# A change to a kernel

A Trainium2 kernel in raw Bass. Each change is traced through the code before it is run; then its result is given, and at the end why.

## The inputs

From the reference program:

~~~python
kernel_name = 'mk_recurrent_d1_jaxref_r8_1de646'
_drawn_inputs = setup_inputs
def setup_inputs(seed: int=0):
    np.random.seed(seed)
    _w = jnp.asarray
    def _L0_attn_setup():
        import jax, jax.numpy as jnp
        import numpy as np
        import math
        B, S, D, H = (4, 256, 128, 16)
        DK = D // H
        key = jax.random.key(seed)
        ks = jax.random.split(key, 5)
        scale = 1.0 / math.sqrt(D)
        return {'x': jax.random.normal(ks[0], (B, S, D), dtype=jnp.float32), 'Wv': jax.random.normal(ks[1], (D, D), dtype=jnp.float32) * scale, 'bv': jax.random.normal(ks[2], (D,), dtype=jnp.float32) * scale, 'Wo': jax.random.normal(ks[3], (D, D), dtype=jnp.float32) * scale, 'bo': jax.random.normal(ks[4], (D,), dtype=jnp.float32) * scale}
    _L0_attn_in = _L0_attn_setup()
    def _L0_ffn_setup():
        import jax, jax.numpy as jnp
        import numpy as np
        E = 8
        TOP_K = 2
        LN_EPS = 1e-05
        def _layernorm(x, g, b):
            mu = jnp.mean(x, axis=-1, keepdims=True)
            var = jnp.var(x, axis=-1, keepdims=True)
            return (x - mu) * jax.lax.rsqrt(var + LN_EPS) * g + b
        key = jax.random.key(seed)
        ks = jax.random.split(key, 4)
        B, T, H, HF = (4, 256, 128, 256)
        s_in = 1.0 / np.sqrt(H)
        s_hid = 1.0 / np.sqrt(HF)
        return {'x': jax.random.normal(ks[0], (B, T, H), dtype=jnp.float32), 'ln_g': jnp.ones((H,), dtype=jnp.float32), 'ln_b': jnp.zeros((H,), dtype=jnp.float32), 'rW': jax.random.normal(ks[1], (H, E), dtype=jnp.float32) * s_in, 'rb': jnp.zeros((E,), dtype=jnp.float32), 'W1': jax.random.normal(ks[2], (E, H, HF), dtype=jnp.float32) * s_in, 'b1': jnp.zeros((E, HF), dtype=jnp.float32), 'W2': jax.random.normal(ks[3], (E, HF, H), dtype=jnp.float32) * s_hid, 'b2': jnp.zeros((E, H), dtype=jnp.float32)}
    _L0_ffn_in = _L0_ffn_setup()
    _d = {'L0_attn_x': _L0_attn_in['x'], 'L0_attn_Wv': _L0_attn_in['Wv'], 'L0_attn_bv': _L0_attn_in['bv'], 'L0_attn_Wo': _L0_attn_in['Wo'], 'L0_attn_bo': _L0_attn_in['bo'], 'L0_ffn_ln_g': _L0_ffn_in['ln_g'], 'L0_ffn_ln_b': _L0_ffn_in['ln_b'], 'L0_ffn_rW': _L0_ffn_in['rW'], 'L0_ffn_rb': _L0_ffn_in['rb'], 'L0_ffn_W1': _L0_ffn_in['W1'], 'L0_ffn_b1': _L0_ffn_in['b1'], 'L0_ffn_W2': _L0_ffn_in['W2'], 'L0_ffn_b2': _L0_ffn_in['b2']}
    _x0 = _d['L0_attn_x']
    _d['L0_attn_x'] = jax.random.normal(jax.random.fold_in(jax.random.key(seed), 1), (4, 1024, 128), dtype=_x0.dtype)
    del _x0
    return _d
def setup_inputs(seed=0):
    import zlib
    import numpy as np
    out = dict(_drawn_inputs(seed))
    spreads = {'L0_ffn_ln_g': (1.0, 0.2),
     'L0_ffn_ln_b': (0.0, 0.1),
     'L0_ffn_rb': (0.0, 0.1),
     'L0_ffn_b1': (0.0, 0.292),
     'L0_ffn_b2': (0.0, 0.1)}
    factors = {}
    for name, (base, spread) in spreads.items():
        noise = np.random.default_rng([zlib.crc32(name.encode()), seed]).standard_normal(out[name].shape)
        drawn = base * np.exp(spread * noise) if base else spread * noise
        out[name] = jnp.asarray(drawn.astype(out[name].dtype))
    for name, factor in factors.items():
        out[name] = (out[name] * factor).astype(out[name].dtype)
    return out
~~~

## The kernel

This version passes the check below. Parts that the changes do not touch are left out, as marked.

~~~python
from contextlib import ExitStack
import concourse.bass as bass
import numpy as np
from concourse import mybir
F32 = mybir.dt.float32
F32R = mybir.dt.float32r
BF16 = mybir.dt.bfloat16
I32 = mybir.dt.int32
U32 = mybir.dt.uint32
ALU = mybir.AluOpType
ACT = mybir.ActivationFunctionType
X = mybir.AxisListType.X
P = 128
B, S, D = 4, 1024, 128
H = 16
DK = D // H
N = B * S
NT = N // P
BLK = 512
NB = N // BLK
TB = BLK // P
E = 8
HF = 256
FC = HF // P
EPS = 1e-5
HG = H // 4
KT = S // P
QH = S // BLK
NU = B * HG
US = QH * KT
STEPS = NU * US
QR = D // DK
RH = S // QR
UT = 4 * RH // P
HR = RH // QH
assert HR == 32
PARTS = 2
EARLY_PARTS = 4
PROWS = 3 * DK
MPARTS = 2
KROWS = PROWS + MPARTS
VW = DK + 1
VPAD = H * VW + 32 - VW
SCALE = float(DK) ** -0.5
N2_LIMIT = 400.0
M2_LIMIT = float(np.float32(0.99 * N2_LIMIT / (D + 1) / 2))
M2_LIMIT_BITS = int(np.float32(M2_LIMIT).view(np.int32))
CREDIT = 2
ES = 4
PART_LOADS = 4 * 4
EXACT_LAST = PART_LOADS + 2 * 4
KQ_LOADS = 4 * 2
HI_ROW, LO_ROW, M_ROW = DK, 2 * DK, 4 * DK
HEAD_ROWS = M_ROW + MPARTS
SPARE_ROW = HEAD_ROWS
X_CHUNKS = ((0, 4), (4, 4), (8, 8), (16, 8), (24, 8))
NORMS = ((0, 8), (8, 8), (16, 16))
WARM = 4
EARLY = NB // B
TW = D + E
PT_RING = 4
VLAG = 2
HALVES = 2
HT = NT // HALVES
SLOTS = HT * 2 + E
QUADS = SLOTS // 4
HALF_ROWS = SLOTS * P
GELU_QUADS = 2
ROW_RING = 6
LOAD_TILES = 2
ROW_LOADS = ROW_RING // LOAD_TILES
W1W = HF + FC
W2W = FC * D + D
RANK_AT = ((4, 4, 5, 5, 6, 6), (17, 18, 19, 20, 22, 23))
COUNT_AT = (9, 24)
ASSIGN_AT = ((9, 10, 10, 11, 12), (25, 26, 27, 28, 30))
SCALE_Z_AT = ((7, 8, 8, 9), (18, 20, 22, 23))
EXP_AT = (12, 21)
WEIGH_AT = ((13, 13, 14), (31, 32, 33))
BIAS_AT = 13
COPY_HI_AT = 16
KEEP_W2_AT = 10
BIAS_COLS = 4
NORM_AT = 25
ZERO_AT = 8
SCALE_W1_AT = (17, 18, 20, 22)
SCATTER_AT = (13, 34)
MOE_AT = 39
MOE_STEP = 1.19
LOAD_LAG = 5
PLACE_AT = (57, 80)
BURST = 6
SILU_TILES = 4
SILUS = NT // SILU_TILES
CONSTS = 8
def timetable():
    uses = {}
    for n in range(NU - 1):
        uses[US * (n + 1) + 3] = [("turn", n)]
        uses[US * (n + 1) + 5] = [("project", n)]
    at = {}
    def place(what, earliest):
        g = int(earliest)
        while g in uses:
            g += 1
        uses[g] = [what]
        at[what] = g
        return g
    def both(kind, q, t):
        for i in range(4):
            t = max(t, place((kind, q, i), t) + 1 - MOE_STEP) + MOE_STEP
        return t
    def burst(first, t):
        g = int(t) + 2
        while g in uses:
            g += 1
        downs = [("down", first + i // 4, i % 4) for i in range(8)]
        uses[g] = downs[:BURST]
        at.update({what: g for what in uses[g]})
        t = g + 3
        for what in downs[BURST:]:
            t = max(t, place(what, t) + 1 - MOE_STEP) + MOE_STEP
        return g, t
    for h in range(HALVES):
        place(("count", h), COUNT_AT[h])
    for part in range(E * FC // BIAS_COLS):
        place(("bias", part), BIAS_AT + part)
    for g in range(EARLY, NB):
        place(("norm", g), NORM_AT + (g - EARLY) * 3 // 2)
    t = MOE_AT
    for k in range(QUADS):
        t = both("up", k, t)
    first, t = burst(0, t)
    gelu = [first]
    t = both("up", QUADS, t)
    t = both("up", QUADS + 1, t)
    for k in range(2, QUADS):
        t = both("down", k, t)
        t = both("up", QUADS + k, t)
    second, t = burst(QUADS, t)
    gelu.append(second)
    for k in range(2, QUADS):
        t = both("down", QUADS + k, t)
    uses[STEPS + 3] = [("turn", NU - 1)]
    uses[STEPS + 5] = [("project", NU - 1)]
    order = {}
    for g in sorted(uses):
        for what in uses[g]:
            order[what] = len(order)
    load = [at["down", (h + 1) * QUADS - 1, 3] + LOAD_LAG for h in range(HALVES)]
    return uses, at, order, gelu, load
USES, AT, ORDER, GELU_AT, LOAD_AT = timetable()
TURN_Z_AT = [AT["up", q, 0] - 1 for q in range(HALVES * QUADS)]
COMBINE_AT = [[g + 3 + i * 3 // 4 for i in range(HT)] for g in LOAD_AT]
SILU_AT = [COMBINE_AT[c * SILU_TILES // HT][c * SILU_TILES % HT + SILU_TILES - 1] + 2 for c in range(SILUS)]
GATE_AT = [g + 1 for g in SILU_AT]
Y_AT = {n: max(GATE_AT[n * UT // SILU_TILES] + 1 + n * UT % SILU_TILES, US * (n + 1) + 6) for n in range(NU)}
def build(nc, x, Wv, bv, Wo, bo, ln_g, ln_b, rW, rb, W1, b1, W2, b2, out):
    ctx = ExitStack()
    with ctx:
        def sb(name, shape, dt=F32):
            return ctx.enter_context(nc.sbuf_tensor(name, shape, dt))
        def sem(name):
            return ctx.enter_context(nc.semaphore(name))
        x_tok = sb("x_tok", [P, NT, D])
        xn_tok = sb("xn_tok", [P, NT, D])
        s_tok = sb("s_tok", [P, NT, D])
        pre = sb("pre", [P, QUADS, 4 * HF])
        v_tok = sb("v_tok", [P, NT, VPAD])
        exps = sb("exps", [P, ES, 4, BLK])
        k_ring = sb("k_ring", [P, 2, S], F32R)
        q_ring = sb("q_ring", [P, 2, S], F32R)
        w1_ring = sb("w1_ring", [P, 2, 4, W1W])
        w2_ring = sb("w2_ring", [P, 2, 4, W2W])
        z_ring = sb("z_ring", [P, 2, BLK])
        o_ring = sb("o_ring", [P, 2, 4, D])
        zT = sb("zT", [P, 2, BLK])
        rows_in_sb = sb("rows_in_sb", [P, ROW_RING, 2, D])
        o_turned = sb("o_turned", [P, QH, QR, 32])
        attn = sb("attn", [P, QH, QR, DK])
        attnT = sb("attnT", [P, 4 * RH])
        rden = sb("rden", [P, QH, QR])
        act_dummy = sb("act_dummy", [1, 1])
        ident = sb("ident", [P, P])
        ones = sb("ones", [1, 1])
        head_sel = sb("head_sel", [P, H], BF16)
        earlier = sb("earlier", [P, P], BF16)
        every = sb("every", [P, P], BF16)
        before = sb("before", [P, E, E], BF16)
# ... lines 190 to 234 left out
        past = pre[:, 2, 0:SLOTS * E].rearrange("p (s e) -> p s e", e=E)
        def routing(quad, first, count):
            return pre[:, quad, first * HT * E:(first + count) * HT * E].rearrange("p (t e) -> p t e", e=E)
        lg = routing(4, 0, 1)
        ex = routing(4, 1, 1)
# ... lines 240 to 243 left out
        sums = routing(5, 0, 3).rearrange("p (a t) e -> p a t e", a=2)
        z0 = pre[:, QUADS - 4:QUADS, :].rearrange("p a (t d) -> p (a t) d", d=D)
        Z0_QUAD = QUADS - 4
        w1_stage = w1_ring[:, :, :, :].rearrange("p a s f -> p (a s f)")[:, 0:E * HF].rearrange("p (e f) -> p e f", e=E)
        n2T = exps[0:H, 0:2, :, :].rearrange("p a b n -> p (a b n)")
# ... lines 249 to 252 left out
        pair = [ctx.enter_context(nc.psum_tensor(f"pair{i}", [P, 2, BLK], F32)) for i in range(3)]
        bank_v = ctx.enter_context(nc.psum_tensor("bank_v", [P, BLK], F32))
        bank_f = ctx.enter_context(nc.psum_tensor("bank_f", [P, BLK], F32))
# ... lines 256 to 258 left out
        p_dram = nc.dram_tensor("p_dram", [H, HEAD_ROWS + 1, N], F32)
        w1_dram = nc.dram_tensor("w1_dram", [E, P, W1W], F32)
        w2_dram = nc.dram_tensor("w2_dram", [E, P, W2W], F32)
        z_dram = [nc.dram_tensor(f"z_dram{h}", [HALF_ROWS, D], F32) for h in range(HALVES)]
        place_dram = [nc.dram_tensor(f"place_dram{h}", [HALF_ROWS, 1], I32) for h in range(HALVES)]
        o_dram = nc.dram_tensor("o_dram", [2 * N + HALVES * HALF_ROWS, D], F32)
# ... lines 265 to 351 left out
        def later_norms(g):
            return (p_hi, p_lo, m_blk)[(g - EARLY) // 2][0:H, g % 2:g % 2 + 1, :]
        x_v = x.rearrange("b s d -> (b s) d").rearrange("(t p) d -> p t d", p=P)
        out_rows = out.rearrange("b s d -> (b s) d")
        def stored(g):
            return 16 * (EARLY_PARTS + g // 2 * PARTS)
        def written(*use):
            return ORDER[use] + 1
        block = ctx.enter_context(nc.Block())
        @block.sync
        def _(sp):
            def load_x(c):
                first, count = X_CHUNKS[c]
                sp.dma_start(x_tok[:, first:first + count, :], x_v[:, first:first + count, :]).then_inc(x_in[c], 16)
            load_x(0)
            sp.dma_start(wv_sb, Wv).then_inc(wv_in, 16)
# ... lines 368 to 370 left out
            R = E * FC
# ... lines 372 to 385 left out
            def keep_w2():
                for c in range(FC):
                    sp.dma_start(w2_dram[:, :, c * D:(c + 1) * D], W2[:, c * P:(c + 1) * P, :]).then_inc(w2_kept, 16)
                for e in range(E):
                    sp.dma_start(w2_dram[e, :, FC * D:W2W], b2[e:e + 1, :].broadcast_to([P, D])).then_inc(w2_kept, 16)
            def zero_z(h):
                z_rows = z_dram[h][:, :].rearrange("(p a r) d -> p a r d", p=P, a=2)
                for a in range(2):
                    sp.dma_start(z_rows[:, a, :, :], s_tok[:, 0:SLOTS // 2, :]).then_inc(z_zeroed[h], 16)
            def load_head(batch, first_head, j, slot, loaded):
                head = p_dram[bass.ds(first_head + j, 1), :, bass.ds(batch * S, S)].rearrange("h r n -> (h r) n")
                hi, both = head[HI_ROW:HI_ROW + DK, :], head[HI_ROW:HI_ROW + 2 * DK, :]
                first = 32 * j
                sp.dma_start(k_ring[first:first + DK, slot, :].bitcast(F32), hi).then_inc(loaded, 16)
                sp.dma_start(k_ring[first + DK:first + 3 * DK, slot, :].bitcast(F32), both).then_inc(loaded, 16)
                sp.dma_start(q_ring[first:first + 2 * DK, slot, :].bitcast(F32), both).then_inc(loaded, 16)
                sp.dma_start(q_ring[first + 2 * DK:first + 3 * DK, slot, :].bitcast(F32), hi).then_inc(loaded, 16)
            def load_stabiliser(n, j, loaded):
                tokens = slice((n // HG) * S, (n // HG + 1) * S)
                sp.dma_start(q_ring[32 * j + PROWS:32 * j + KROWS, n % 2, :].bitcast(F32),
                             p_dram[(n % HG) * 4 + j, M_ROW:HEAD_ROWS, tokens]).then_inc(loaded, 16)
            def load_keys(n):
                for j in range(4):
                    sp.dma_start(k_ring[32 * j:32 * j + PROWS, n % 2, :].bitcast(F32),
                                 p_dram[(n % HG) * 4 + j, 0:PROWS, (n // HG) * S:(n // HG + 1) * S]).then_inc(kq_in[n % 2], 16)
            def load_queries(n):
                for j in range(4):
                    sp.dma_start(q_ring[32 * j:32 * j + KROWS, n % 2, :].bitcast(F32),
                                 p_dram[(n % HG) * 4 + j, HI_ROW:HEAD_ROWS, (n // HG) * S:(n // HG + 1) * S]).then_inc(kq_in[n % 2], 16)
            def load_unit(n):
                if n >= 2:
                    sp.wait_ge(pv_done, (n - 1) * US)
                if n == HG:
                    sp.wait_ge(hi_copied, 32)
                    sp.wait_ge(later_kept, (NB - EARLY) * 16)
                load_keys(n)
                load_queries(n)
            for g in range(NB):
                tokens = slice(g * BLK, (g + 1) * BLK)
                sp.wait_ge(parts_ready, g + 1)
                hi_rows = (0, HI_ROW, LO_ROW + DK) if g < EARLY else (HI_ROW,)
                for row in hi_rows:
                    sp.dma_start(p_dram[:, row:row + DK, tokens], p_hi[:, g % 2, :]).then_inc(parts_stored[g % 2], 16)
# ... lines 429 to 447 left out
            def store_norms(g):
                sp.wait_ge(bank_f_read, written("norm", g))
                sp.dma_start(p_dram[:, bass.ds(m_row, 1), g * BLK:(g + 1) * BLK], later_norms(g)).then_inc(later_kept, 16)
# ... lines 451 to 470 left out
            def load_w1(q):
                h, k = divmod(q, QUADS)
                if k == 0:
                    sp.wait_ge(expert_ready, h + 1)
                if q == 0:
                    sp.wait_ge(w1_kept, 32)
                if q >= 2:
                    sp.wait_ge(bank_f_read, written("up", q - 2, 3))
                for a in range(4):
                    e = sp.value_load(expert_i[0:1, h, 4 * k + a:4 * k + a + 1], min_val=0, max_val=E - 1)
                    sp.dma_start(w1_ring[:, q % 2, a, :], w1_dram[bass.ds(e, 1), :, :].rearrange("e p f -> (e p) f")
                                 ).then_inc(w1_in[q % 2], 16)
            def load_w2(q):
                h, k = divmod(q, QUADS)
                if q == 0:
                    sp.wait_ge(w2_kept, 16 * (FC + E))
                if q >= 2:
                    sp.wait_ge(bank_f_read, written("down", q - 2, 3))
                for a in range(4):
                    e = sp.value_load(expert_i[0:1, h, 4 * k + a:4 * k + a + 1], min_val=0, max_val=E - 1)
                    sp.dma_start(w2_ring[:, q % 2, a, :], w2_dram[bass.ds(e, 1), :, :].rearrange("e p f -> (e p) f")
                                 ).then_inc(w2_in[q % 2], 16)
            def load_z(q):
                h, k = divmod(q, QUADS)
                if q == 0:
                    sp.wait_ge(later_kept, (NB - EARLY) * 16)
                if k == 0:
                    sp.wait_ge(scattered[h], HT * 2 * 16)
                if q >= 2:
                    sp.wait_ge(z_turned, q - 1)
                for j in range(4):
                    sp.dma_start(z_ring[32 * j:32 * j + 32, q % 2, :].rearrange("t (b d) -> t b d", d=32),
                                 z_dram[h][k * 4 * P:(k + 1) * 4 * P, 32 * j:32 * j + 32].rearrange("(b t) d -> t b d", t=32)
                                 ).then_inc(z_in[q % 2], 16)
            def clear_places():
                sp.wait_ge(places_ready, 1)
                for h in range(HALVES):
                    sp.dma_start(place_dram[h][:, :].rearrange("(p s) o -> p (s o)", p=P), slot_place[:, h, :]).then_inc(places_zeroed, 16)
            def load_places(h):
                sp.wait_ge(placed[h], HT * 2 * 16)
                sp.dma_start(slot_place[:, h, :], place_dram[h][:, :].rearrange("(p s) o -> p (s o)", p=P)).then_inc(slot_place_in[h], 16)
            def load_rows(h, i):
                t = h * HT + i
                if i == 0:
                    for c in range(2):
                        sp.wait_ge(o_stored[c], (h + 1) * QUADS // 2 * 64)
                if t >= ROW_RING:
                    sp.wait_ge(combined, t - ROW_RING + LOAD_TILES)
                sp.dma_start(rows_in_sb[:, t % ROW_RING:t % ROW_RING + LOAD_TILES, :, :],
                             o_dram[t * P * 2:(t + LOAD_TILES) * P * 2, :].rearrange("(t p c) d -> p t c d", p=P, c=2)
                             ).then_inc(rows_loaded[t // LOAD_TILES % ROW_LOADS], 16)
            def store_y(n):
                sp.wait_ge(y_ready, n + 1)
                sp.dma_start(out_rows[n * UT * P:(n + 1) * UT * P, :].rearrange("(t p) d -> p t d", p=P),
                             s_tok[:, n * UT:(n + 1) * UT, :]).then_inc(y_stored, 16)
            for g in range(STEPS + 1):
                n, k = divmod(g, US)
                for h in range(HALVES):
                    for i in range(0, HT, LOAD_TILES):
                        if g == LOAD_AT[h] + i * 3 // 4:
                            load_rows(h, i)
                if k == VLAG and 1 <= n < NU - 1:
                    load_unit(n + 1)
                if g == COPY_HI_AT:
                    for row in (0, LO_ROW + DK):
                        sp.dma_start(p_dram[:, row:row + DK, EARLY * BLK:], p_dram[:, HI_ROW:HI_ROW + DK, EARLY * BLK:]).then_inc(hi_copied, 16)
                if g == SCALE_W1_AT[-1] + 1:
                    sp.wait_ge(w1_scaled, 1)
                    sp.dma_start(w1_dram[:, :, 0:HF].rearrange("e p f -> p e f"), w1_stage).then_inc(w1_kept, 16)
                    sp.dma_start(w1_dram[:, :, HF:W1W].rearrange("e p c -> p e c"),
                                 b1p[:, :].rearrange("p (e c) -> p e c", c=FC)).then_inc(w1_kept, 16)
                for e in range(EARLY, NB):
                    if g == AT["norm", e] + 1:
                        store_norms(e)
                if g == ZERO_AT:
                    zero_z(1)
                if g == KEEP_W2_AT:
                    keep_w2()
                    clear_places()
                for h in range(HALVES):
                    if g == PLACE_AT[h] + 23:
                        load_places(h)
                for q in range(HALVES * QUADS):
                    if g == (TURN_Z_AT[q - 2] + 1 if q >= 2 else MOE_AT - 3):
                        load_z(q)
                    if g == (AT["up", q - 2, 3] + 1 if q >= 2 else MOE_AT - 6 + 2 * q):
                        load_w1(q)
                    if g == (AT["down", q - 2, 3] + 1 if q >= 2 else MOE_AT + 16 + 6 * q):
                        load_w2(q)
                for n in range(NU - 1):
                    if Y_AT[n] + 1 == g:
                        store_y(n)
            for n in range(NU):
                if n == NU - 1 or Y_AT[n] + 1 > STEPS:
                    store_y(n)
            sp.wait_ge(y_stored, NU * 16)
        @block.gpsimd
        def _(pool):
            pool.memset(ident[:, :], 0.0).then_inc(pool_chain, 1)
            pool.memset(head_sel[:, :], 0.5).then_inc(pool_chain, 1)
            pool.memset(before[:, :, :], 1.0).then_inc(pool_chain, 1)
            pool.memset(earlier[:, :], 1.0).then_inc(pool_chain, 1)
            pool.wait_ge(pool_chain, 4)
            pool.affine_select(out=ident[:, :], in_=ident[:, :], compare_op=ALU.not_equal, fill=1.0, base=0,
                               pattern=[[-1, P]], channel_multiplier=1).then_inc(consts_ready, 1)
            pool.affine_select(out=head_sel[:, :], in_=head_sel[:, :], compare_op=ALU.is_ge, fill=0.0, base=0,
                               pattern=[[-DK, H]], channel_multiplier=1).then_inc(pool_chain, 1)
            pool.wait_ge(pool_chain, 5)
            pool.affine_select(out=head_sel[:, :], in_=head_sel[:, :], compare_op=ALU.is_ge, fill=0.0, base=DK - 1,
                               pattern=[[DK, H]], channel_multiplier=-1).then_inc(consts_ready, 1)
            pool.affine_select(out=before[:, :, :], in_=before[:, :, :], compare_op=ALU.is_gt, fill=0.0, base=0,
                               pattern=[[1, E], [-1, E]], channel_multiplier=0).then_inc(consts_ready, 1)
            pool.affine_select(out=earlier[:, :], in_=earlier[:, :], compare_op=ALU.is_gt, fill=0.0, base=0,
                               pattern=[[1, P]], channel_multiplier=-1).then_inc(consts_ready, 1)
            pool.memset(ones[:, :], 1.0).then_inc(consts_ready, 1)
            pool.memset(every[:, :], 1.0).then_inc(consts_ready, 1)
            pool.memset(v_tok[:, :, H * VW:VPAD], 0.0).then_inc(consts_ready, 1)
            v_heads = v_tok[:, :, 0:H * VW].rearrange("p t (h v) -> p t h v", v=VW)
            pool.memset(v_heads[:, :, :, DK], 1.0).then_inc(consts_ready, 1)
            pool.iota(slot_row, pattern=[[P, SLOTS]], base=0, channel_multiplier=0,
                      allow_small_or_imprecise_dtypes=True).then_inc(consts_ready, 1)
            pool.iota(slot_place[:, :, :], pattern=[[HALF_ROWS, HALVES], [1, SLOTS]], base=2 * N, channel_multiplier=SLOTS)
            pool.iota(token_place[:, :, :], pattern=[[2 * P, NT], [1, 2]], base=0, channel_multiplier=2).then_inc(places_ready, 1)
            def split(g):
                src = pT[g % PT_RING]
                hi = p_hi[:, g % 2, :]
                pool.wait_ge(pT_copied, g + 1)
                pool.tensor_tensor(sqT[:, g, :], src, src, ALU.mult).then_inc(sq_ready, 1)
                if g >= 2:
                    pool.wait_ge(parts_stored[g % 2], stored(g - 2))
                pool.tensor_copy(hi.bitcast(F32R), src).then_inc(pool_chain, 1)
                pool.wait_ge(pool_chain, 6 + g)
                pool.tensor_tensor(p_lo[:, g % 2, :].bitcast(F32R), src, hi, ALU.subtract).then_inc(parts_ready, 1)
            for g in range(NB):
                split(g)
            def scatter(h, i):
                if i == 0:
                    pool.wait_ge(dest_ready, h + 1)
                    pool.wait_ge(z_zeroed[h], 16 * 2)
                if i % TB == 0:
                    pool.wait_ge(z0_ready, h * HT // TB + i // TB + 1)
                for c in range(2):
                    pool.indirect_dma_start(z_dram[h][:, :], bass.IndirectOffsetOnAxis(dest_i[:, h, c, i:i + 1].bitcast(U32), 0),
                                            z0[:, h * HT + i, :], None).then_inc(scattered[h], 16)
            def place(h, i):
                if i == 0:
                    pool.wait_ge(places_zeroed, 32)
                for c in range(2):
                    pool.indirect_dma_start(place_dram[h][:, :], bass.IndirectOffsetOnAxis(place_i[:, h, c, i:i + 1].bitcast(U32), 0),
                                            token_place[:, h * HT + i, c:c + 1], None).then_inc(placed[h], 16)
            def store_o(q, i):
                h, k = divmod(q, QUADS)
                pool.wait_ge(bank_f_read, written("down", q, i))
                if k == 0 and i == 0:
                    pool.wait_ge(slot_place_in[h], 16)
                pool.indirect_dma_start(o_dram[:, :], bass.IndirectOffsetOnAxis(slot_place[:, h, 4 * k + i:4 * k + i + 1].bitcast(U32), 0),
                                        o_ring[:, q % 2, i, :], None).then_inc(o_stored[q % 2], 16)
            for g in range(STEPS + 1):
                for h in range(HALVES):
                    if 0 <= g - SCATTER_AT[h] < HT:
                        scatter(h, g - SCATTER_AT[h])
                    for i in range(HT):
                        if g == PLACE_AT[h] + i * 7 // 5:
                            place(h, i)
                for q in range(HALVES * QUADS):
                    for i in range(4):
                        if g == AT["down", q, i]:
                            store_o(q, i)
        @block.scalar
        def _(act):
# ... lines 641 to 654 left out
            def root(c):
                act.wait_ge(variance_ready, c + 1)
                if c < len(NORMS):
                    some = slice(NORMS[c][0], NORMS[c][0] + NORMS[c][1])
                    nc.scalar.activation(rstd[:, some], veps[:, some], ACT.Sqrt).then_inc(root_ready, 1)
                else:
                    nc.scalar.activation(rstd2[:, :], veps2, ACT.Sqrt).then_inc(root_ready, 1)
            def normalise(g):
                if (c := {first // TB: c for c, (first, _) in enumerate(NORMS)}.get(g)) is not None:
                    act.wait_ge(norm_ready, c + 1)
                for t in range(g * TB, (g + 1) * TB):
                    ins = nc.scalar.activation(xn_tok[:, t, :], x_tok[:, t, :], ACT.Identity, bias=shift[:, t:t + 1],
                                               scale=rstd[:, t:t + 1])
                ins.then_inc(xn_ready, 1)
            def copy_xT(g):
                act.wait_ge(xT_tr, g + 1)
                if g >= 2:
                    act.wait_ge(p_mm, g - 1)
                nc.scalar.copy(xnT[:, g % 2, :], pair[0][:, g % 2, :]).then_inc(xT_copied, 1)
            def project(g):
                act.wait_ge(pT_mm, g + 1)
                if g >= PT_RING:
                    act.wait_ge(parts_ready, g - PT_RING + 1)
                nc.scalar.activation(pT[g % PT_RING], pair[1][:, g % 2, :], ACT.Identity, bias=bv_col).then_inc(pT_copied, 1)
# ... lines 679 to 693 left out
            def gelu(h):
                act.wait_ge(bank_f_read, written("up", (h + 1) * QUADS - 1, 3))
                for k in range(0, QUADS, GELU_QUADS):
                    part = pre[:, k:k + GELU_QUADS, :]
                    nc.scalar.activation(part, part, ACT.Gelu).then_inc(gelu_done, 1)
            def tanh_half(c):
                act.wait_ge(combined, (c + 1) * SILU_TILES)
                if c >= 2:
                    act.wait_ge(gate_ready, c - 1)
                part = xn_tok[:, c * SILU_TILES:(c + 1) * SILU_TILES, :].rearrange("p t d -> p (t d)")
                nc.scalar.activation(th[:, c % 2, :], part, ACT.Tanh, scale=0.5).then_inc(tanh_ready, 1)
# ... lines 705 to 724 left out
        def _(dve):
# ... lines 726 to 728 left out
            def link(ins, beside=None):
                links[0] += 1
                ins.then_inc(dve_chain, 1)
                at = links[0]
                if beside is not None:
                    beside()
                dve.wait_ge(dve_chain, at)
            def invert(root, variance):
                some = newton[:, 0:variance.shape[1]]
                link(nc.vector.reciprocal(root, root))
                link(nc.vector.scalar_tensor_tensor(out=some, in0=root, scalar=-0.5, in1=root, op0=ALU.mult, op1=ALU.mult))
                link(nc.vector.tensor_tensor(some, some, variance, ALU.mult))
                link(nc.vector.scalar_tensor_tensor(out=root, in0=some, scalar=1.5, in1=root, op0=ALU.add, op1=ALU.mult))
            tiles = iter(range(NT))
            def statistics():
                t = next(tiles)
                for chunk, (start, _) in enumerate(X_CHUNKS):
                    if t == start:
                        dve.wait_ge(x_in[chunk], 16)
                return nc.vector.bn_stats(stats[:, t, :], x_tok[:, t, :])
            def norm1(c, first, count, beside=None):
                some = slice(first, first + count)
                for t in range(first, first + count):
                    ins = nc.vector.bn_aggr(mv[:, t, :], stats[:, t, :])
                link(ins)
# ... lines 754 to 761 left out
            def variance2():
                nc.vector.scalar_tensor_tensor(out=veps2, in0=veps[:, :], scalar=EPS, in1=mv[:, :, 1],
                                               op0=ALU.mult, op1=ALU.add).then_inc(variance_ready, 1)
            def norm2():
                dve.wait_ge(root_ready, len(NORMS) + 1)
                invert(rstd2[:, :], veps2)
                link(nc.vector.tensor_tensor(veps2, veps[:, :], rstd[:, :], ALU.mult))
                link(nc.vector.tensor_tensor(rstd2[:, :], rstd2[:, :], veps2, ALU.mult))
            def sum_gram():
                dve.wait_ge(gram_mm, 1)
                dve.wait_ge(consts_ready, 2)
                heads = gram.rearrange("p (h d) -> p h d", d=DK)
                link(nc.vector.tensor_tensor(heads, bank_g[0][:, 0:D].rearrange("p (h d) -> p h d", d=DK),
                                             head_sel[:, :].unsqueeze(2).broadcast_to([P, H, DK]), ALU.mult))
                link(nc.vector.scalar_tensor_tensor(out=gram, in0=gram, scalar=-1.0, in1=gram, op0=ALU.mult, op1=ALU.max))
                nc.vector.tensor_reduce(row_sum[:, :], gram, X, ALU.add).then_inc(row_sum_ready, 1)
            def keep_m2():
                dve.wait_ge(row_sum_tr, 1)
                nc.vector.tensor_reduce(m2[:, :], bank_g[1][0:1, 0:P], X, ALU.max).then_inc(m2_ready, 1)
            def choose_m_row():
                dve.wait_ge(m2_ready, 1)
                link(nc.vector.tensor_scalar(m_row_f, m2[:, :], M2_LIMIT, float(SPARE_ROW - M_ROW), ALU.is_gt, ALU.mult))
                link(nc.vector.tensor_scalar(m_row_f, m_row_f, float(M_ROW), None, ALU.add))
                nc.vector.tensor_copy(m_row_i[:, :], m_row_f).then_inc(m_row_ready, 1)
            def keep_p(g):
                dve.wait_ge(p_mm, g + 1)
                v_heads = v_tok[:, g * TB:(g + 1) * TB, 0:H * VW].rearrange("p t (h v) -> p t h v", v=VW)
                bias = bv_bc.rearrange("p (h d) -> p h d", d=DK).unsqueeze(1).broadcast_to([P, TB, H, DK])
                nc.vector.tensor_tensor(v_heads[:, :, :, 0:DK], p_rows[:, :, 0:D].rearrange("p t (h d) -> p t h d", d=DK), bias, ALU.add)
                nc.vector.tensor_copy(lg_all[:, g * TB:(g + 1) * TB, :], p_rows[:, :, D:TW]).then_inc(p_copied, 1)
            def keep_n2(g):
                dve.wait_ge(n2_mm, g + 1)
                nc.vector.tensor_scalar(m_blk[:, g, :].bitcast(F32R), bank_v[0:H, :], -1.0, None, ALU.mult).then_inc(n2_copied, 1)
            def router_weights():
                dve.wait_ge(wt_copied, 1)
                dve.wait_ge(small_in, 16)
                nc.vector.tensor_copy(b_wide, b_col.broadcast_to([P, P]))
                nc.vector.tensor_scalar(rwg, rw_sb[:, :], g_col, None, ALU.mult).then_inc(router_in, 1)
            def keep_router_bias():
                dve.wait_ge(biases_mm, 1)
                dve.wait_ge(bias_in, 32)
                link(nc.vector.tensor_tensor(rconst[:, :], bank_f[:, NT * E:NT * E + E], rb_bc[:, :], ALU.add))
            def keep_logits(h):
                mine = lg_all[:, h * HT:(h + 1) * HT, :]
                wide = [P, HT, E]
                link(nc.vector.tensor_tensor(mine, mine,
                                             rstd2[:, h * HT:(h + 1) * HT].unsqueeze(2).broadcast_to(wide), ALU.mult))
                nc.vector.tensor_tensor(mine, mine, rconst[:, :].unsqueeze(1).broadcast_to(wide), ALU.add).then_inc(logits_kept, 1)
                dve.wait_ge(logits_kept, h + 1)
            def take(count):
                for _ in range(count):
                    ins = statistics()
                link(ins)
# ... lines 815 to 833 left out
            with dve.If(m2_bits > M2_LIMIT_BITS):
                with dve.Fori(0, NU // 2) as w:
                    for i in range(2):
                        for k in range(US):
                            qh, kt = divmod(k, KT)
                            for half in range(2):
# ... lines 840 to 842 left out
                                nc.vector.tensor_reduce(into.rearrange("p t h -> p (t h)"), pair[half][:, :, :], X,
                                                        ALU.max).then_inc(exact_max, 1)
                dve.wait_ge(exact_max, NU * US * 2 + CREDIT)
                nc.vector.tensor_reduce(row_max2, row_max, X, ALU.max).then_inc(exact_max2, 1)
                for g in range(NB):
                    dve.wait_ge(exact_tr, g + 1)
# ... lines 849 to 854 left out
            def scale_z(h, part):
                some = slice(h * HT + part * TB, h * HT + (part + 1) * TB)
                nc.vector.tensor_tensor(z0[:, some, :], xn_tok[:, some, :],
                                        rstd2[:, some].unsqueeze(2).broadcast_to([P, TB, D]), ALU.mult).then_inc(z0_ready, 1)
            def scale_w1(part):
                if part == 0:
                    dve.wait_ge(w1_staged, 16)
                    dve.wait_ge(bank_f_written, written("bias", E * FC // BIAS_COLS - 1))
                some = slice(2 * part, 2 * part + 2)
                ins = nc.vector.tensor_scalar(w1_stage[:, some, :], w1_stage[:, some, :], g_col, None, ALU.mult)
                if part == 3:
                    ins.then_inc(w1_scaled, 1)
            def rank_experts(h, part):
# ... lines 868 to 870 left out
                if part == 0:
                    if h == 0:
                        nc.vector.memset(sums, 0.0)
                        link(nc.vector.memset(ends[:, :, :], 0.0))
                    link(nc.vector.tensor_reduce(red[:, :], lg_all[:, h * HT:(h + 1) * HT, :], X, ALU.max))
                    nc.vector.tensor_tensor(lg, lg_all[:, h * HT:(h + 1) * HT, :], red[:, :].unsqueeze(2).broadcast_to([P, HT, E]),
                                            ALU.subtract).then_inc(router_d, 1)
# ... lines 878 to 889 left out
            def weigh(h, part):
# ... lines 891 to 896 left out
                elif part == 1:
                    link(nc.vector.scalar_tensor_tensor(out=ex, in0=rank, scalar=1.5, in1=ex, op0=ALU.is_lt, op1=ALU.mult))
                    link(nc.vector.tensor_reduce(red[:, :], ex, X, ALU.add))
                    link(nc.vector.tensor_scalar(red[:, :], red[:, :], 1e-8, None, ALU.max))
                    link(nc.vector.reciprocal(red2[:, :], red[:, :]))
                elif part == 2:
# ... lines 903 to 956 left out
            def turn_z(q):
                dve.wait_ge(z_in[q % 2], (q // 2 + 1) * 16 * 4)
                if q >= 2:
                    dve.wait_ge(bank_f_written, written("up", q - 2, 3))
                nc.vector.transpose(zT[:, q % 2, :], z_ring[:, q % 2, :]).then_inc(z_turned, 1)
            def combine(h, i):
                t = h * HT + i
                dve.wait_ge(rows_loaded[t // LOAD_TILES % ROW_LOADS], (t // ROW_RING + 1) * 16)
                link(nc.vector.scalar_tensor_tensor(out=xn_tok[:, t, :], in0=rows_in_sb[:, t % ROW_RING, 0, :],
                                                    scalar=weight[:, h, 0, i:i + 1], in1=xn_tok[:, t, :], op0=ALU.mult, op1=ALU.add))
                nc.vector.scalar_tensor_tensor(out=xn_tok[:, t, :], in0=rows_in_sb[:, t % ROW_RING, 1, :],
                                               scalar=weight[:, h, 1, i:i + 1], in1=xn_tok[:, t, :], op0=ALU.mult, op1=ALU.add
                                               ).then_inc(combined, 1)
            def gate(c):
                dve.wait_ge(tanh_ready, c + 1)
                part = xn_tok[:, c * SILU_TILES:(c + 1) * SILU_TILES, :].rearrange("p t d -> p (t d)")
                nc.vector.scalar_tensor_tensor(out=part, in0=th[:, c % 2, :], scalar=1.0, in1=part, op0=ALU.add, op1=ALU.mult
                                               ).then_inc(gate_ready, 1)
            def finish_y(n):
                dve.wait_ge(gate_ready, n * UT // SILU_TILES + 1)
                some = slice(n * UT, (n + 1) * UT)
                link(nc.vector.tensor_tensor(s_tok[:, some, :], s_tok[:, some, :], xn_tok[:, some, :], ALU.mult))
                nc.vector.scalar_tensor_tensor(out=s_tok[:, some, :], in0=s_tok[:, some, :], scalar=0.5, in1=x_tok[:, some, :],
                                               op0=ALU.mult, op1=ALU.add).then_inc(y_ready, 1)
            def turn_out(m):
                qh = m % QH
                dve.wait_ge(pv_done, (m + 1) * KT)
                nc.vector.transpose(o_turned[:, qh, :, :], bank_v[:, :].rearrange("p (r s) -> p s r", s=QR)
                                    ).then_inc(o_turned_ready, 1)
                dve.wait_ge(o_turned_ready, m + 1)
                link(nc.vector.reciprocal(rden[:, qh, :], o_turned[:, qh, :, DK]))
                nc.vector.tensor_tensor(attn[:, qh, :, :], o_turned[:, qh, :, 0:DK],
                                        rden[:, qh, :].unsqueeze(2).broadcast_to([P, QR, DK]), ALU.mult).then_inc(attn_ready, 1)
            def read_bank(what, *arg):
                dve.wait_ge(bank_f_written, written(what, *arg))
                if what == "turn":
                    ins = nc.vector.tensor_copy(attnT[:, :].rearrange("p (j a r) -> p a j r", j=4, a=QH),
                                                bank_f[:, 0:4 * RH].rearrange("p (a j r) -> p a j r", j=4, a=QH))
                elif what == "project":
                    n = arg[0]
                    if n == 0:
# ... lines 998 to 1000 left out
                    ins = nc.vector.tensor_tensor(s_tok[:, n * UT:(n + 1) * UT, :],
                                                  bank_f[:, 0:UT * D].rearrange("p (t d) -> p t d", t=UT),
                                                  bo_bc[:, :].unsqueeze(1).broadcast_to([P, UT, D]), ALU.add)
                elif what == "bias":
                    some = slice(arg[0] * BIAS_COLS, (arg[0] + 1) * BIAS_COLS)
                    ins = nc.vector.tensor_tensor(b1p[:, some], bank_f[:, 0:BIAS_COLS], cols[:, some], ALU.add)
                elif what == "norm":
                    g = arg[0]
                    if g == EARLY:
# ... lines 1010 to 1012 left out
                    ins = nc.vector.tensor_scalar(later_norms(g).rearrange("h a n -> h (a n)").bitcast(F32R), bank_f[0:H, :], -1.0, None, ALU.mult)
                elif what == "count":
                    ins = nc.vector.tensor_copy(counts, bank_f[:, 0:2 * HT * E].rearrange(
                        "p (a t e) -> p a t e", a=2, e=E))
                elif what == "up":
                    q, i = arg
                    h, k = divmod(q, QUADS)
                    if k == Z0_QUAD and i == 0 and h == 0:
                        for c in range(HALVES):
# ... lines 1022 to 1024 left out
                    ins = nc.vector.tensor_tensor(pre[:, k, i * HF:(i + 1) * HF].rearrange("p (c t) -> p c t", c=FC),
                                                  bank_f[:, 0:HF].rearrange("p (c t) -> p c t", c=FC),
                                                  w1_ring[:, q % 2, i, HF:W1W].unsqueeze(2).broadcast_to([P, FC, P]), ALU.add)
                elif what == "down":
                    q, i = arg
                    if i == 0:
# ... lines 1031 to 1034 left out
                ins.then_inc(bank_f_read, 1)
                dve.wait_ge(bank_f_read, written(what, *arg))
            def beside(g):
                for q in range(HALVES * QUADS):
                    if g == TURN_Z_AT[q]:
                        turn_z(q)
# ... lines 1041 to 1086 left out
        def _(pe):
# ... lines 1088 to 1090 left out
            def keep_warm(count):
                for _ in range(count):
                    nc.tensor.matmul(bank_v[:, 0:P], ident[:, :], ident[:, :], start=True, stop=True)
# ... lines 1094 to 1101 left out
            R = E * FC + 3
# ... lines 1103 to 1105 left out
            def project_bias():
                nc.tensor.matmul(bank_f[:, NT * E:NT * E + E], b_wide, rw_sb[:, :], start=True, stop=True).then_inc(biases_mm, 1)
            def turn_x(g):
                pe.wait_ge(xn_ready, g + 1)
                if g >= 2:
                    pe.wait_ge(xT_copied, g - 1)
                for t in range(TB):
                    ins = nc.tensor.transpose(pair[0][:, g % 2, t * P:(t + 1) * P], xn_tok[:, g * TB + t, :], ident[:, :])
                ins.then_inc(xT_tr, 1)
            def project_p(g):
                pe.wait_ge(xT_copied, g + 1)
                if g >= 2:
                    pe.wait_ge(pT_copied, g - 1)
                nc.tensor.matmul(pair[1][:, g % 2, :], wvT, xnT[:, g % 2, :], start=True, stop=True).then_inc(pT_mm, 1)
            def rows_p(g):
                if g == 0:
                    pe.wait_ge(router_in, 1)
                else:
                    pe.wait_ge(p_copied, g)
                for t in range(TB):
                    ins = nc.tensor.matmul(p_rows[:, t, 0:TW], xnT[:, g % 2, t * P:(t + 1) * P], wv_rw[:, :], start=True, stop=True)
                ins.then_inc(p_mm, 1)
            def norms_p(g):
                pe.wait_ge(sq_ready, g + 1)
                if g >= 1:
                    pe.wait_ge(n2_copied, g)
                nc.tensor.matmul(bank_v[0:H, :], head_sel[:, :], sqT[:, g, :], start=True, stop=True).then_inc(n2_mm, 1)
            def prologue():
                for s in range(NB):
                    turn_x(s)
                    if s >= 1:
                        project_p(s - 1)
                        rows_p(s - 1)
                    if s == 3:
                        project_bias()
                    if 2 <= s < 2 + EARLY:
                        norms_p(s - 2)
                project_p(NB - 1)
            def first_scores(h):
                if h == 0:
                    pe.wait_ge(xT_copied, NB)
                elif h == 1:
                    pe.wait_ge(pT_copied, NB)
                else:
                    pe.wait_ge(p_copied, NB)
                scores(h // 2, h % 2)
            def scores(g, half):
                n, k = divmod(g, US)
                qh, kt = divmod(k, KT)
                h = 2 * g + half
                if k == 0 and half == 0:
                    pe.wait_ge(kq_in[n % 2], 16 * (n // 2 + 1) * KQ_LOADS)
                if h >= 3:
                    pe.wait_ge(exp_done, h - 2)
                for j in range(2 * half, 2 * half + 2):
                    ins = nc.tensor.matmul(pair[h % 3][:, j % 2, :], k_ring[32 * j:32 * j + KROWS, n % 2, kt * P:(kt + 1) * P],
                                           q_ring[32 * j:32 * j + KROWS, n % 2, qh * BLK:(qh + 1) * BLK], start=True, stop=True)
                ins.then_inc(scores_done, 1)
# ... lines 1164 to 1199 left out
            def values(g):
# ... lines 1201 to 1208 left out
                for j in range(4):
                    first = VW * ((n % HG) * 4 + j)
                    ins = nc.tensor.matmul(bank_v[32 * j:32 * j + 32, :], v_tok[:, (n // HG) * KT + kt, first:first + 32],
                                           exps[:, g % ES, j, :], start=(kt == 0), stop=(kt == KT - 1))
                ins.then_inc(pv_done, 1)
            def write_bank(what, *arg):
                before_it = ORDER[(what, *arg)]
                if before_it:
# ... lines 1217 to 1251 left out
                elif what == "down":
                    q, i = arg
                    h, k = divmod(q, QUADS)
                    if i == 0:
                        pe.wait_ge(w2_in[q % 2], (q // 2 + 1) * 16 * 4)
                        pe.wait_ge(gelu_done, h * QUADS // GELU_QUADS + k // GELU_QUADS + 1)
                    for c in range(FC):
                        ins = nc.tensor.matmul(bank_f[:, 0:D], pre[:, k, (i * FC + c) * P:(i * FC + c + 1) * P],
# ... lines 1260 to 1274 left out
_INS = ['L0_attn_x', 'L0_attn_Wv', 'L0_attn_bv', 'L0_attn_Wo', 'L0_attn_bo', 'L0_ffn_ln_g', 'L0_ffn_ln_b', 'L0_ffn_rW',
        'L0_ffn_rb', 'L0_ffn_W1', 'L0_ffn_b1', 'L0_ffn_W2', 'L0_ffn_b2']
def kernel(**inputs):
# ... lines 1278 to 1282 left out
    for name in _INS:
        a = _np.ascontiguousarray(inputs[name])
        arrays[f"in_{name}"] = a
        args.append(nc.dram_tensor(f"in_{name}", a.shape, mybir.dt.from_np(a.dtype), kind="ExternalInput").ap())
    result = nc.dram_tensor("out_x", (B, S, D), F32, kind="ExternalOutput").ap()
# ... lines 1288 to 1291 left out
~~~

## The check

Each version is built for the chip and then run in the instruction-level simulator with its race detector on. The run must end, and the outputs must be finite and agree with the reference within bounds. A version can fail by a data race, a semaphore race, a deadlock, NaN or inf, wrong values, a read of memory that it has not written, or a refusal by the build. The simulator fills memory that was never written with NaN and refuses most reads of bytes that still belong to an earlier tile.

## Change 1, to the kernel above

~~~diff
--- before.py
+++ after.py
@@ -86,10 +86,10 @@
 SCALE_W1_AT = (17, 18, 20, 22)
 SCATTER_AT = (13, 34)
 MOE_AT = 39
-MOE_STEP = 1.19
+MOE_STEP = 1.34
 LOAD_LAG = 5
 PLACE_AT = (57, 80)
-BURST = 6
+BURST_QUADS = 3
 SILU_TILES = 4
 SILUS = NT // SILU_TILES
 CONSTS = 8
@@ -114,13 +114,9 @@
         g = int(t) + 2
         while g in uses:
             g += 1
-        downs = [("down", first + i // 4, i % 4) for i in range(8)]
-        uses[g] = downs[:BURST]
+        uses[g] = [("down", first + i // 4, i % 4) for i in range(4 * BURST_QUADS)]
         at.update({what: g for what in uses[g]})
-        t = g + 3
-        for what in downs[BURST:]:
-            t = max(t, place(what, t) + 1 - MOE_STEP) + MOE_STEP
-        return g, t
+        return g, g + 3
     for h in range(HALVES):
         place(("count", h), COUNT_AT[h])
     for part in range(E * FC // BIAS_COLS):
@@ -135,11 +131,12 @@
     t = both("up", QUADS, t)
     t = both("up", QUADS + 1, t)
     for k in range(2, QUADS):
-        t = both("down", k, t)
+        if k >= BURST_QUADS:
+            t = both("down", k, t)
         t = both("up", QUADS + k, t)
     second, t = burst(QUADS, t)
     gelu.append(second)
-    for k in range(2, QUADS):
+    for k in range(BURST_QUADS, QUADS):
         t = both("down", QUADS + k, t)
     uses[STEPS + 3] = [("turn", NU - 1)]
     uses[STEPS + 5] = [("project", NU - 1)]
@@ -525,6 +522,9 @@
                              s_tok[:, n * UT:(n + 1) * UT, :]).then_inc(y_stored, 16)
             for g in range(STEPS + 1):
                 n, k = divmod(g, US)
+                for q in range(HALVES * QUADS):
+                    if g == (min(AT["down", q - 2, 3] + 1, AT["down", q, 0]) if q >= 2 else MOE_AT + 16 + 6 * q):
+                        load_w2(q)
                 for h in range(HALVES):
                     for i in range(0, HT, LOAD_TILES):
                         if g == LOAD_AT[h] + i * 3 // 4:
@@ -555,8 +555,6 @@
                         load_z(q)
                     if g == (AT["up", q - 2, 3] + 1 if q >= 2 else MOE_AT - 6 + 2 * q):
                         load_w1(q)
-                    if g == (AT["down", q - 2, 3] + 1 if q >= 2 else MOE_AT + 16 + 6 * q):
-                        load_w2(q)
                 for n in range(NU - 1):
                     if Y_AT[n] + 1 == g:
                         store_y(n)
~~~

### Trace

1. The diff in order.
 - `MOE_STEP` goes from 1.19 to 1.34, and `BURST = 6` becomes `BURST_QUADS = 3`. Every step number from `timetable()` moves.
 - `burst` puts 12 downs (three quads) into one step and returns `g, g + 3`.
 - Downs of quad 2 leave the first loop, and the second half's loop starts at quad 3.
 - `load_w2(q)` moves to the head of the SP step, at `min(AT["down", q - 2, 3] + 1, AT["down", q, 0])`. It touches `w2_ring` slot q%2, `w2_in` and `bank_f_read`.
 - The old `load_w2` call is removed.

2. Constants: NT = 32, HT = 16, SLOTS = 40, QUADS = 10. QH = 2 and KT = 8, so US = 16. NU = 16 and STEPS = 256. SP and Pool run `for g in range(STEPS + 1)`, so their last step is 256.

3. Burst and `w2_ring`. Downs of q = 0, 1, 2 share one step, and q = 2 reuses slot 0. Can q = 2 obtain its weights? `load_w2(2)` falls in the burst step and waits `bank_f_read >= written("down", 0, 3)`. The first four downs need only slot 0's first load, issued at step 55. PE's down 2 then waits `w2_in[0] >= 2 * 64`. SP waits on work that does not need SP's later lines of that step: z and w1 loads for earlier ups, and `load_places(0)` at step 80, are already issued. For q = 3 the minimum is burst + 1. No cycle appears in the printed lines.

4. `o_ring` has two slots as well, so down 2 overwrites what `store_o(0, i)` reads. Pool issues stores in q order in the burst step, each waiting on its own `bank_f_read` and the first also on `slot_place_in[0]`, which `load_places(0)` at step 80 raises. Those of q = 0 therefore do not need the read of q = 2. The DVE wait on `o_stored` would sit in `read_bank`'s left-out lines 1031 to 1034, so it cannot be checked.

5. Gelu. Down k = 2 waits `gelu_done >= 2 // 2 + 1 = 2`. `gelu(0)` issues all five parts in a row with one wait before the first, so part two follows part one. `pre` quad 2 is next written by up 12. That comes after both down 2 and ups 10 and 11 in `ORDER`, and the bank count hands over in that order. This closes.

6. Now the timetable itself: does the longer step still fit in 256? Steps 16(n+1)+3 and 16(n+1)+5 are taken by turn and project: 51, 53, 67, 69, ..., 227, 229, 243, 245. `both` uses `t = max(t, place(...) + 1 - 1.34) + 1.34`.
 - From t = 39: placements 39, 40, 41, 43, 44, 45, 47, 48, 49. Then 51.06 is taken, giving 52 and t = 53.00. That is taken too, giving 54 and t = 55.00. That is 11 placements.
 - The pattern repeats with 11 placements per 16 steps: 22 done at t = 71, 33 at t = 87.
 - Placements 34 to 40 go to 87, 88, 89, 91, 92, 93, 95; t = 96.38. The first burst is at 98, and t = 101.

7. Middle stretch: ups 10 and 11 (8), up 12 (4), then quads 3 to 9 with 8 each (56), which makes 68.
 - 101 is taken, giving 102 and t = 103.00.
 - 103, 104, 105, 107, 108, 109, 111, 112, 113, 116, 118 follow, so 12 are done at t = 119.00.
 - 23 are done at 135, 34 at 151, 45 at 167, 56 at 183, 67 at 199. The 68th is at 199 and t = 200.34.
 - The second burst is at 202, and t = 205.

8. Last stretch: quads 3 to 9, 28 downs.
 - 205, 206, 207, 209, 210; 211.70 is taken, giving 212 and t = 213.04; that is taken, giving 214 and t = 215.00. That is 7.
 - 215, 216, 217, 219, 220, 221, 223, 224, 225 make 16; then 228, 230, t = 231.00, 18 done.
 - 231, 232, 233, 235, 236, 237, 239, 240, 241 make 27. Then 243.06 is taken, giving 244 for the 28th.
 So `at["down", 19, 3]` = 244 and `LOAD_AT[1]` = 244 + 5 = 249.

9. The same arithmetic for the old constants, as a check on the method. With 1.19 there are 13 placements per 16 steps and the first burst is at 90. After its two leftover downs, 72 placements follow; the second burst is at 186. Two leftovers and 32 more end at 230. `LOAD_AT[1]` = 235, and the last row load is at 235 + 14*3//4 = 245, inside 256. The old schedule fits; the new one ends 14 steps later, despite 12 fewer single placements.

10. Row loads for half 1 fire at `g == LOAD_AT[h] + i * 3 // 4` with i = 0, 2, ..., 14: 249, 250, 252, 253, 255, 256, 258, 259. SP's loop stops at 256. `load_rows(1, 12)` and `load_rows(1, 14)` are never issued. After the loop SP runs only `store_y(n)` and `sp.wait_ge(y_stored, NU * 16)`; no printed tail picks them up.

11. Consequence on the consumer side. `combine(1, 12)` has t = 28 and waits `rows_loaded[28 // 2 % 3 = 2] >= (28 // 6 + 1) * 16 = 80`. Increments on index 2 come from load chunks 2, 5, 8, 11 and 14; chunk 14 is the missing one, so it stops at 64. `COMBINE_AT[1]` runs from 252 to 263, `SILU_AT[7]` is 265, `GATE_AT[7]` is 266 and `Y_AT[15]` is at least 267.

12. Can an unseen tail rescue it? The DVE and ACT main loops are left out (`beside` partly). If they run past 256, DVE stops at the wait of step 11. If they end near 256, `finish_y(15)` is not issued at all. Otherwise `finish_y(15)` needs `gate_ready >= 8`, hence `tanh_half(7)` and `combined >= 32`. In each case `y_ready` cannot reach 16, while SP waits `y_ready >= n + 1` for n = 15. Only SP prints a call of `load_rows`, so no other engine supplies the increment.

13. Weighing. The ring reuse in the burst appears ordered where lines are visible; the `o_ring` wait is hidden. The missing row loads are certain on every schedule, because they follow from build-time integers. No operand shape or legality changed, so the build has no printed reason to refuse. The forecast is a run that never ends: SP, and probably DVE, wait for counts that nobody raises.

Verdict before the run: it deadlocks (chance of passing: 4 in 100).

### Result

The version deadlocked.

~~~text
DeadlockException: Deadlock detected!
simulate(): machine quiescent with 17 timeline(s) still parked — deadlock:
  core 0 I-11896: parked on SemWait { wait: SyncWait { sync_type: semaphore, id: 97, ant_name: Some("barrier_Pool_Activation_PE_DVE_SP_release"), wait_mode: sem_ge_imm, wait_value: Some(1), wait_reg: None }, receive_overhead_ns: 12 }
  core 0 I-11902: parked on SemWait { wait: SyncWait { sync_type: semaphore, id: 96, ant_name: Some("barrier_Pool_Activation_PE_DVE_SP_gather"), wait_mode: sem_ge_imm, wait_value: Some(4), wait_reg: None }, receive_overhead_ns: 8 }
  core 0 I-2937: parked on SemWait { wait: SyncWait { sync_type: semaphore, id: 192, ant_name: Some("y_ready"), wait_mode: sem_ge_imm, wait_value: Some(9), wait_reg: None }, receive_overhead_ns: 0 }
  core 0 I-5149: parked on SemWait { wait: SyncWait { sync_type: semaphore, id: 189, ant_name: Some("combined"), wait_mode: sem_ge_imm, wait_value: Some(28), wait_reg: None }, receive_overhead_ns: 4 }
  core 0 I-7493: parked on SemWait { wait: SyncWait { sync_type: semaphore, id: 190, ant_name: Some("tanh_ready"), wait_mode: sem_ge_imm, wait_value: Some(7), wait_reg: None }, receive_overhead_ns: 7 }
[cut]
~~~

## Trying a fix

Steps 8 and 10 found the overrun. In the cut message `tanh_half(6)` wants `combined` 28, `gate(6)` `tanh_ready` 7 and `store_y(8)` `y_ready` 9, so combines are likely dropped too. A repair must end the downs by step 230 as before; only `MOE_STEP = 1.34` is at fault.

~~~diff
--- before.py
+++ after.py
@@ -87,5 +87,5 @@
 SCATTER_AT = (13, 34)
 MOE_AT = 39
-MOE_STEP = 1.34
+MOE_STEP = 1.25
 LOAD_LAG = 5
 PLACE_AT = (57, 80)
~~~

With 1.25 there are 12 placements per 16 steps. The bursts fall at 94 and 190 and the last down at 230. `LOAD_AT[1]` is 235, the passing kernel's value, and its last row load is at 245, inside every loop that served that kernel. The 12-down burst and the moved `load_w2` stay. The risk is a hidden `o_ring` wait or a left-out lag around the bursts; the printed waits order both. Chance of passing: 86 in 100.

The patched version passed the check.

The run confirms the shorter timetable (the patched version was not run on a chip). It cures the fault and gives up the pacing of 1.34. "must end the downs by step 230" is false: the row loads alone allow 241, though the combines, which come later, set a tighter limit in a DVE loop that is left out. "the printed waits order both" is false: a DVE wait for `o_ring` reuse, if any, lies in left-out lines. The dropped combines need not be a guess: SP has left its loop, so the row load for `combine(1, 11)` was issued at 256, yet `combined` stays below 28 while DVE is parked in `gate(6)`. So `combine(1, 11)`, planned for 260, was not issued ahead of that gate. A smaller `LOAD_LAG` alone would probably not have been enough: even at 0 the last combine falls at 258, and `finish_y(8)`, planned for 258 as well, was not issued ahead of `gate(6)` either.

## Why change 1 failed

The code's rule: a step-driven action whose planned step exceeds the last loop trip, and which no code after the loop picks up, is never issued, while waits for its count remain. The loops issue by equality with build-time steps. Before the change `MOE_STEP = 1.19` protected them, with the last combine at 249.

A chip would hang too (not run): the Trainium skill's hang page names unsatisfiable semaphore waits as a cause.

The trace in hindsight. Right outcome and root: steps 6 to 8 and 10 decided it, and their numbers recount correctly. The row loads that step 10 finds missing are not what the parked waits report, though: `combined` stops below 28 for want of combines whose row loads were issued. The trace did not foresee that the same overrun drops combines in the left-out DVE loop. Step 12 names a wait that SP has but does not reach, `y_ready >= n + 1` for n = 15: SP parks at n = 8. Its branch "DVE stops at the wait of step 11" did not occur either: the parked wait on `tanh_ready` is that of `gate(6)`, and `combine(1, 12)`, planned for 261, was not issued ahead of it. Its other branch, "If they end near 256, `finish_y(15)` is not issued at all", does not hold: the kernel before the change has `Y_AT[15]` = 262 and passes, so DVE does issue a `finish_y(15)` planned past 256. Step 1 is false in "Every step number from `timetable()` moves": the turns, projects, counts, biases and norms keep their steps, and the first up stays at 39. Steps 4 and 12 rested on left-out lines. The burst of steps 3 to 5 stands unchanged in the patched version, which passes.

To carry over. When a pacing constant of a build-time timetable changes, recount the last planned step of every action derived from it, and compare it with the final trip of the loops that issue those actions by equality. An action planned past that trip is safe only if code after the loop issues it.
